# A change to a kernel

A Trainium2 kernel in Tile for eight cores. Each change is traced through the code before it is run; then its result is given, and at the end why.

## The inputs

From the reference program:

~~~python
kernel_name = 'mk_seq_preln_d1_jaxref_r8_c1e600'
_drawn_inputs = setup_float32
def setup_float32(seed: int=0):
    np.random.seed(seed)
    _w = jnp.asarray
    def _L0_attn_setup():
        import jax, jax.numpy as jnp
        import numpy as np
        import math
        N_HEADS = 16
        def _rope_tables(seq_len, head_dim):
            pos = jnp.arange(seq_len, dtype=jnp.float32)
            freqs = jnp.exp(jnp.arange(0, head_dim, 2, dtype=jnp.float32) * (-math.log(10000.0) / head_dim))
            angles = pos[:, None] * freqs[None, :]
            cos_emb = jnp.zeros((seq_len, head_dim), jnp.float32).at[:, 0::2].set(jnp.cos(angles))
            sin_emb = jnp.zeros((seq_len, head_dim), jnp.float32).at[:, 1::2].set(jnp.sin(angles))
            return (cos_emb, sin_emb)
        key = jax.random.key(0)
        ks = jax.random.split(key, 5)
        B, S, D = (2, 256, 128)
        scale = 1.0 / math.sqrt(D)
        return {'x': jax.random.normal(ks[0], (B, S, D), jnp.float32), 'Wq': jax.random.normal(ks[1], (D, D), jnp.float32) * scale, 'Wk': jax.random.normal(ks[2], (D, D), jnp.float32) * scale, 'Wv': jax.random.normal(ks[3], (D, D), jnp.float32) * scale, 'Wo': jax.random.normal(ks[4], (D, D), jnp.float32) * scale}
    _L0_attn_in = _L0_attn_setup()
    def _L0_ffn_setup():
        import jax, jax.numpy as jnp
        import numpy as np
        B, S, H, F, E = (4, 256, 128, 512, 8)
        key = jax.random.key(0)
        ks = jax.random.split(key, 8)
        s = 1.0 / np.sqrt(H)
        sf = 1.0 / np.sqrt(F)
        return {'x': jax.random.normal(ks[0], (B, S, H), jnp.float32), 'wr': jax.random.uniform(ks[1], (H, E), jnp.float32, -s, s), 'br': jax.random.uniform(ks[2], (E,), jnp.float32, -s, s), 'w1': jax.random.uniform(ks[3], (E, H, F), jnp.float32, -s, s), 'b1': jax.random.uniform(ks[4], (E, F), jnp.float32, -s, s), 'w2': jax.random.uniform(ks[5], (E, F, H), jnp.float32, -sf, sf), 'b2': jax.random.uniform(ks[6], (E, H), jnp.float32, -sf, sf)}
    _L0_ffn_in = _L0_ffn_setup()
    _d = {'L0_attn_x': _L0_attn_in['x'], 'L0_attn_Wq': _L0_attn_in['Wq'], 'L0_attn_Wk': _L0_attn_in['Wk'], 'L0_attn_Wv': _L0_attn_in['Wv'], 'L0_attn_Wo': _L0_attn_in['Wo'], 'L0_ffn_wr': _L0_ffn_in['wr'], 'L0_ffn_br': _L0_ffn_in['br'], 'L0_ffn_w1': _L0_ffn_in['w1'], 'L0_ffn_b1': _L0_ffn_in['b1'], 'L0_ffn_w2': _L0_ffn_in['w2'], 'L0_ffn_b2': _L0_ffn_in['b2']}
    _x0 = _d['L0_attn_x']
    _d['L0_attn_x'] = jax.random.normal(jax.random.fold_in(jax.random.key(0), 1), (4, 1024, 128), dtype=_x0.dtype)
    del _x0
    return _d
def setup_float32(seed=0):
    import zlib
    import numpy as np
    out = dict(_drawn_inputs(seed))
    spreads = {}
    factors = {'L0_ffn_b1': 3.119}
    for name, (base, spread) in spreads.items():
        noise = np.random.default_rng([zlib.crc32(name.encode()), seed]).standard_normal(out[name].shape)
        drawn = base * np.exp(spread * noise) if base else spread * noise
        out[name] = jnp.asarray(drawn.astype(out[name].dtype))
    for name, factor in factors.items():
        out[name] = (out[name] * factor).astype(out[name].dtype)
    return out
def setup_inputs():
    return {k: jnp.asarray(v).astype(jnp.bfloat16) for k, v in setup_float32(0).items()}
~~~

## The kernel

This version passes the check below. Lines that stand in the diff are not repeated here, as marked.

~~~python
import math
import ml_dtypes
import numpy as np
import concourse.bass as bass
from concourse import mybir
DT = mybir.dt
# ... lines 7 to 17 stand in the diff
    return {P + "x": (("core_a", "core_b"), None, None)}
def _tables():
    pos = np.arange(S, dtype=np.float64)
    fr = np.exp(np.arange(0, HD, 2, dtype=np.float64) * (-math.log(10000.0) / HD))
    ang = pos[:, None] * fr[None, :]
    t = np.zeros((2, 128, 512), np.float64)
    for half in range(2):
        for q in range(NT):
            tok = half * 512 + np.arange(128) * NT + q
            cols = q * 128 + np.arange(128)
            for j in range(4):
                for i in range(4):
                    t[half, 32 * j + 2 * i, cols] = np.cos(ang[tok, i])
                    t[half, 32 * j + 2 * i + 1, cols] = -np.sin(ang[tok, i])
                t[half, 32 * j + 8, cols] = 1.0
    sel = np.zeros((128, 512), np.float32)
    for h in range(H):
        g, j = divmod(h, 4)
        for r in range(8):
            sel[h * 8 + 2 * (r // 2), g * 128 + 32 * j + r] = 1.0
    ident = np.eye(128, dtype=np.float32)
    cb = np.concatenate([sel, ident], 1).astype(ml_dtypes.bfloat16)
    bcol = np.zeros((128, 1), np.float32)
    for j in range(4):
        bcol[32 * j + 8] = 1.0
    iota = np.tile(np.arange(8, dtype=np.float32)[None], (128, 1))
    cf = np.concatenate([bcol, iota, ident], 1).astype(np.float32)
    return t.astype(np.float16), cb, cf
def kernel(tc, ins, outs):
    nc = tc.nc
    tab_np, cb_np, cf_np = _tables()
    tab_d = nc.inline_tensor(tab_np, name="rope_tab")
    cb_d = nc.inline_tensor(cb_np, name="const_bf")
# ... lines 51 to 64 stand in the diff
        cb = kp.tile([128, 640], BF, name="cb")
# ... lines 66 to 194 stand in the diff
                n = len(grp)
# ... lines 196 to 364 stand in the diff
~~~

## The check

Each version is built for the chip and then run in the instruction-level simulator with its race detector on. The run must end, and the outputs must be finite and agree with the reference within bounds. A version can fail by a data race, a semaphore race, a deadlock, NaN or inf, wrong values, a read of memory that it has not written, or a refusal by the build. The simulator fills memory that was never written with NaN and refuses most reads of bytes that still belong to an earlier tile. Tile gives a tile its slot at its first write; tiles of one tag take their slots in the order in which the code first writes them, while other ready work may be reordered; a deadlock over slots is found when the kernel is built.

## Change 1, to the kernel above

~~~diff
--- before.py
+++ after.py
@@ -7,11 +7,11 @@
 A = mybir.AluOpType
 AF = mybir.ActivationFunctionType
 AX = mybir.AxisListType.X
+ENG = mybir.EngineType
 BF, F32, F16 = DT.bfloat16, DT.float32, DT.float16
 S, D, H, HD, E, F = 1024, 128, 16, 8, 8, 512
 EPS = 1e-5
 NT = 4
-QB = 256
 P = "L0_attn_"
 G = "L0_ffn_"
 def input_shard_spec():
@@ -51,14 +51,27 @@
     cf_d = nc.inline_tensor(cf_np, name="const_f32")
     x_d = ins[P + "x"]
     out = outs[0]
+    V = nc.vector
     with (
         tc.sbuf_pool(name="keep", bufs=1) as kp,
         tc.sbuf_pool(name="work", bufs=2) as wp,
-        tc.sbuf_pool(name="pexp", bufs=6) as ep,
+        tc.sbuf_pool(name="pexp", bufs=4) as ep,
         tc.psum_pool(name="psc", bufs=2) as psc,
         tc.psum_pool(name="ppv", bufs=1) as ppv,
         tc.psum_pool(name="pms", bufs=1) as pms,
     ):
+        msb = pms.tile([128, 2, 256], F32, name="msb")
+        turn = [0]
+        def ms(shape, dt):
+            turn[0] ^= 1
+            ap = msb[: shape[0], turn[0], :]
+            if dt == BF:
+                ap = ap.bitcast(BF)
+            n = int(np.prod(shape[1:]))
+            ap = ap[:, :n]
+            if len(shape) == 3:
+                ap = ap.rearrange("p (a b) -> p a b", b=shape[2])
+            return ap
         half = nc.sync.partition_id() % 2
         xo = kp.tile([128, 8, 128], BF, name="xo")
         tab = kp.tile([128, 2, 512], F16, name="tab")
@@ -66,129 +79,177 @@
         cf = kp.tile([128, 137], F32, name="cf")
         wqk = kp.tile([128, 2, 128], BF, name="wqk")
         wvo = kp.tile([128, 2, 128], BF, name="wvo")
-        xr = x_d[0].rearrange("(h p q) d -> h p q d", h=2, q=NT)
-        hs = [half, 1 - half]
-        for s in range(2):
-            nc.sync.dma_start(out=xo[:, 4 * s : 4 * s + 4, :], in_=xr[bass.ds(hs[s], 1)].squeeze(0))
-        nc.scalar.dma_start(out=cb[:], in_=cb_d[:, :])
-        nc.scalar.dma_start(out=wqk[:, 0, :], in_=ins[P + "Wq"][:, :])
-        nc.scalar.dma_start(out=wqk[:, 1, :], in_=ins[P + "Wk"][:, :])
-        for s in range(2):
-            nc.sync.dma_start(out=tab[:, s, :], in_=tab_d[bass.ds(hs[s], 1)].squeeze(0))
-        nc.scalar.dma_start(out=wvo[:, 0, :], in_=ins[P + "Wv"][:, :])
-        nc.scalar.dma_start(out=wvo[:, 1, :], in_=ins[P + "Wo"][:, :])
-        nc.scalar.dma_start(out=cf[:], in_=cf_d[:, :])
-        sel, ident = cb[:, 0:512], cb[:, 512:640]
-        bcol, iota8, identf = cf[:, 0:1], cf[:, 1:9], cf[:, 9:137]
         w1 = kp.tile([128, E, F], BF, name="w1")
         w2 = kp.tile([128, 4, E, 128], BF, name="w2")
         wr = kp.tile([128, E], BF, name="wr")
         br = kp.tile([1, E], BF, name="br")
         b1 = kp.tile([E, F], BF, name="b1")
-        b2 = kp.tile([1, E * 128], BF, name="b2")
-        nc.sync.dma_start(out=wr[:], in_=ins[G + "wr"][:, :])
-        nc.sync.dma_start(out=br[:], in_=ins[G + "br"][:].unsqueeze(0))
-        nc.sync.dma_start(out=b1[:], in_=ins[G + "b1"][:, :])
-        nc.sync.dma_start(out=b2[:], in_=ins[G + "b2"][:, :].flatten().unsqueeze(0))
-        nc.sync.dma_start(out=w1[:], in_=ins[G + "w1"][:, :, :].rearrange("e h f -> h e f"))
-        w2r = ins[G + "w2"][:, :, :].rearrange("e (c f) h -> c f e h", c=4)
-        for c in range(4):
-            nc.sync.dma_start(out=w2[:, c], in_=w2r[c])
-        vsp = kp.tile([128, 8, H, 32], BF, name="vsp")
-        nc.gpsimd.memset(vsp[:], 0.0)
-        nc.gpsimd.memset(vsp[:, :, :, 8:9], 1.0)
+        b2 = kp.tile([E, 128], BF, name="b2")
+        xr = x_d[0].rearrange("(h p q) d -> h p q d", h=2, q=NT)
+        hs = [half, 1 - half]
+        sel, ident = cb[:, 0:512], cb[:, 512:640]
+        bcol, iota8, identf = cf[:, 0:1], cf[:, 1:9], cf[:, 9:137]
+        with tc.manual_schedule(engines={ENG.SP}):
+            for s in range(2):
+                nc.sync.dma_start(out=xo[:, 4 * s : 4 * s + 4, :], in_=xr[bass.ds(hs[s], 1)].squeeze(0))
+            for s in range(2):
+                nc.sync.dma_start(out=tab[:, s, :], in_=tab_d[bass.ds(hs[s], 1)].squeeze(0))
+            nc.sync.dma_start(out=cf[:], in_=cf_d[:, :])
+            nc.sync.dma_start(out=wvo[:, 1, :], in_=ins[P + "Wo"][:, :])
+            nc.sync.dma_start(out=wr[:], in_=ins[G + "wr"][:, :])
+            nc.sync.dma_start(out=br[:], in_=ins[G + "br"][:].unsqueeze(0))
+            nc.sync.dma_start(out=b1[:], in_=ins[G + "b1"][:, :])
+            nc.sync.dma_start(out=b2[:], in_=ins[G + "b2"][:, :])
+            nc.sync.dma_start(out=w1[:], in_=ins[G + "w1"][:, :, :].rearrange("e h f -> h e f"))
+            w2r = ins[G + "w2"][:, :, :].rearrange("e (c f) h -> c f e h", c=4)
+            for c in range(4):
+                nc.sync.dma_start(out=w2[:, c], in_=w2r[c])
         epsc = kp.tile([128, 1], F32, name="epsc")
         nc.gpsimd.memset(epsc[:], EPS)
-        mhalf = kp.tile([128, 2], F32, name="mhalf")
+        scr = kp.tile([128, 1], F32, name="scr")
+        vsp = kp.tile([128, 8, H, 9], BF, name="vsp")
+        nc.gpsimd.memset(vsp[:], 1.0)
+        mhalf = kp.tile([128, 4], F32, name="mhalf")
         nc.gpsimd.memset(mhalf[:], -0.5)
         ones_f = kp.tile([1, 128], F32, name="ones_f")
         nc.gpsimd.memset(ones_f[:], 1.0)
-        ones_b = kp.tile([1, 128], BF, name="ones_b")
-        nc.gpsimd.memset(ones_b[:], 1.0)
-        wts = kp.tile([128, 2, 512], BF, name="wts")
-        for m in range(2):
-            pw = psc.tile([128, 3, 512], F32, name="sc")
-            nc.tensor.matmul(pw[:, 0, :], lhsT=wqk[:, m, :], rhs=sel, start=True, stop=True)
-            nc.scalar.activation(wts[:, m, :], pw[:, 0, :], AF.Copy)
-        wvoT = kp.tile([128, 2, 128], BF, name="wvoT")
-        pw = ppv.tile([128, 2, 128], F32, name="pv")
-        for m in range(2):
-            nc.tensor.matmul(pw[:, m, :], lhsT=wvo[:, m, :], rhs=ident, start=True, stop=True)
-        nc.scalar.activation(wvoT[:], pw[:], AF.Copy)
-        wrf = kp.tile([128, E], F32, name="wrf")
-        nc.gpsimd.tensor_copy(wrf[:], wr[:])
-        brf = kp.tile([1, E], F32, name="brf")
-        nc.gpsimd.tensor_copy(brf[:], br[:])
         xnT = kp.tile([128, 8, 128], BF, name="xnT")
-        for s in range(2):
-            st = wp.tile([128, 4, 6], F32, name="st")
-            for q in range(4):
-                nc.vector.bn_stats(st[:, q, :], xo[:, 4 * s + q, :])
-            m2 = wp.tile([128, 4], F32, name="m2")
-            d2 = wp.tile([128, 4], F32, name="d2")
-            v2 = wp.tile([128, 4], F32, name="v2")
-            nc.vector.tensor_tensor(d2[:], st[:, :, 1], st[:, :, 4], A.subtract)
-            nc.vector.tensor_tensor(v2[:], st[:, :, 2], st[:, :, 5], A.add)
-            nc.vector.tensor_tensor(d2[:], d2[:], d2[:], A.mult)
-            nc.vector.scalar_tensor_tensor(v2[:], d2[:], 32.0, v2[:], A.mult, A.add)
-            sd = wp.tile([128, 4], F32, name="sd")
-            nc.scalar.activation(sd[:], v2[:], AF.Sqrt, scale=1.0 / 128, bias=epsc[:])
-            nc.vector.tensor_tensor(m2[:], st[:, :, 1], st[:, :, 4], A.add)
-            nc.vector.tensor_scalar(m2[:], m2[:], 0.5, None, A.mult)
-            rs = wp.tile([128, 4], F32, name="rs")
-            nc.vector.reciprocal(rs[:], sd[:])
-            xn = wp.tile([128, 4, 128], BF, name="xn")
-            for q in range(4):
-                nc.vector.tensor_scalar(
-                    xn[:, q, :], xo[:, 4 * s + q, :], m2[:, q : q + 1], rs[:, q : q + 1], A.subtract, A.mult
-                )
-            pt = psc.tile([128, 4, 128], BF, name="sc")
-            for q in range(4):
-                nc.tensor.transpose(pt[:, q, :], xn[:, q, :], ident)
-            nc.scalar.activation(xnT[:, 4 * s : 4 * s + 4, :], pt[:], AF.Copy)
+        xnTf = xnT[:].rearrange("p q t -> p (q t)")
         ksp = kp.tile([128, 4, 1024], BF, name="ksp")
         qsp = kp.tile([128, 4, 512], BF, name="qsp")
-        def proj_qk(g):
-            for m, s in ((0, 0), (1, 0), (1, 1)):
-                pp = pms.tile([128, 512], F32, name="ms")
-                nc.tensor.matmul(
-                    pp[:],
-                    lhsT=wts[:, m, g * 128 : g * 128 + 128],
-                    rhs=xnT[:, 4 * s : 4 * s + 4, :].rearrange("p q t -> p (q t)"),
-                    start=True,
-                    stop=True,
+        wts = kp.tile([128, 2, 512], BF, name="wts")
+        wvoT = kp.tile([128, 2, 128], BF, name="wvoT")
+        wrf = kp.tile([128, E], F32, name="wrf")
+        brf = kp.tile([1, E], F32, name="brf")
+        def rope(m, g, src, s, c0, n):
+            if m == 0:
+                V.tensor_tensor(qsp[:, g, c0 : c0 + n], src, tab[:, 0, c0 : c0 + n], A.mult)
+            else:
+                V.scalar_tensor_tensor(
+                    ksp[:, g, s * 512 + c0 : s * 512 + c0 + n], src, bcol, tab[:, s, c0 : c0 + n], A.add, A.mult
                 )
-                if m == 0:
-                    nc.vector.tensor_tensor(qsp[:, g, :], pp[:], tab[:, 0, :], A.mult)
-                else:
-                    nc.vector.scalar_tensor_tensor(
-                        ksp[:, g, s * 512 : s * 512 + 512], pp[:], bcol, tab[:, s, :], A.add, A.mult
-                    )
-        def proj_v():
-            for s in range(2):
-                pp = pms.tile([128, 4, 128], F32, name="ms")
+        def proj(m, g, dst, s, c0, n):
+            nc.tensor.matmul(
+                dst,
+                lhsT=wts[:, m, g * 128 : g * 128 + 128],
+                rhs=xnTf[:, s * 512 + c0 : s * 512 + c0 + n],
+                start=True,
+                stop=True,
+            )
+        with tc.manual_schedule(engines={ENG.PE, ENG.Activation}):
+            nc.scalar.dma_start(out=wqk[:, 0, :], in_=ins[P + "Wq"][:, :])
+            nc.scalar.dma_start(out=cb[:], in_=cb_d[:, :])
+            nc.scalar.dma_start(out=wqk[:, 1, :], in_=ins[P + "Wk"][:, :])
+            nc.scalar.dma_start(out=wvo[:, 0, :], in_=ins[P + "Wv"][:, :])
+            nc.scalar.activation(scr[:], epsc[:], AF.Sqrt)
+            pw = psc.tile([128, 3, 512], F32, name="sc")
+            for m in range(2):
+                nc.tensor.matmul(pw[:, m, :], lhsT=wqk[:, m, :], rhs=sel, start=True, stop=True)
+                nc.scalar.activation(wts[:, m, :], pw[:, m, :], AF.Copy)
+            nc.tensor.matmul(pw[:, 2, 0:128], lhsT=wvo[:, 0, :], rhs=ident, start=True, stop=True)
+            st = kp.tile([128, 8, 6], F32, name="st")
+            m2 = kp.tile([128, 8], F32, name="m2")
+            d2 = kp.tile([128, 8], F32, name="d2")
+            v2 = kp.tile([128, 8], F32, name="v2")
+            rs = kp.tile([128, 8], F32, name="rs")
+            nb = kp.tile([128, 4], F32, name="nb")
+            xn = kp.tile([128, 8, 128], BF, name="xn")
+            def stats(s):
+                r = slice(4 * s, 4 * s + 4)
                 for q in range(4):
-                    nc.tensor.matmul(pp[:, q, :], lhsT=xnT[:, 4 * s + q, :], rhs=wvoT[:, 0, :], start=True, stop=True)
-                nc.vector.tensor_copy(
-                    vsp[:, 4 * s : 4 * s + 4, :, 0:8], pp[:].rearrange("p q (h r) -> p q h r", r=8)
-                )
-        proj_qk(0)
-        proj_v()
-        ctxq = {}
-        def attention(b):
-            ctxq[b] = wp.tile([128, 2, 128], BF, name="ctxq")
-            units = [(g, m, j) for g in range(4) for m in range(4) for j in range(4)]
-            groups = [units[i : i + 3] for i in range(0, len(units), 3)]
-            state = {}
+                    V.bn_stats(st[:, 4 * s + q, :], xo[:, 4 * s + q, :])
+                V.tensor_tensor(d2[:, r], st[:, r, 1], st[:, r, 4], A.subtract)
+                V.tensor_tensor(v2[:, r], st[:, r, 2], st[:, r, 5], A.add)
+                V.tensor_tensor(d2[:, r], d2[:, r], d2[:, r], A.mult)
+                V.scalar_tensor_tensor(v2[:, r], d2[:, r], 32.0, v2[:, r], A.mult, A.add)
+                V.tensor_tensor(m2[:, r], st[:, r, 1], st[:, r, 4], A.add)
+                V.tensor_scalar(m2[:, r], m2[:, r], 0.5, None, A.mult)
+            def norm(q, eng):
+                eng.tensor_scalar(xn[:, q, :], xo[:, q, :], m2[:, q : q + 1], rs[:, q : q + 1], A.subtract, A.mult)
+            stats(0)
+            sd = kp.tile([128, 4], F32, name="sd")
+            nc.scalar.activation(sd[:], v2[:, 0:4], AF.Sqrt, scale=1.0 / 128, bias=epsc[:])
+            nc.scalar.activation(scr[:], epsc[:], AF.Exp)
+            V.reciprocal(rs[:, 0:4], sd[:])
+            pt = ms([128, 4, 128], BF)
+            for q in range(4):
+                norm(q, V)
+                nc.tensor.transpose(pt[:, q, :], xn[:, q, :], ident)
+            V.tensor_copy(xnT[:, 0:2, :], pt[:, 0:2, :])
+            nc.scalar.activation(xnT[:, 2:4, :], pt[:, 2:4, :], AF.Copy)
+            pj = psc.tile([128, 3, 512], F32, name="sc")
+            proj(0, 0, pj[:, 1, 0:128], 0, 0, 128)
+            proj(1, 0, pj[:, 0, :], 0, 0, 512)
+            proj(0, 1, pj[:, 1, 128:256], 0, 0, 128)
+            proj(1, 1, pj[:, 2, :], 0, 0, 512)
+            rope(0, 0, pj[:, 1, 0:128], 0, 0, 128)
+            rope(1, 0, pj[:, 0, :], 0, 0, 512)
+            rope(0, 1, pj[:, 1, 128:256], 0, 0, 128)
+            rope(1, 1, pj[:, 2, :], 0, 0, 512)
+            nc.scalar.activation(wvoT[:, 0, :], pw[:, 2, 0:128], AF.Copy)
+            def pre_steps():
+                stats(1)
+                ve = wp.tile([128, 4], F32, name="ve4")
+                V.tensor_scalar(ve[:], v2[:, 4:8], 1.0 / 128, EPS, A.mult, A.add)
+                nc.gpsimd.tensor_tensor(rs[:, 4:8], ve[:], mhalf[:], A.pow)
+                def vproj(s):
+                    for hh in range(2):
+                        pp = ms([128, 2, 128], F32)
+                        for q in range(2):
+                            k = 4 * s + 2 * hh + q
+                            nc.tensor.matmul(pp[:, q, :], lhsT=xnT[:, k, :], rhs=wvoT[:, 0, :], start=True, stop=True)
+                        V.tensor_copy(
+                            vsp[:, 4 * s + 2 * hh : 4 * s + 2 * hh + 2, :, 0:8],
+                            pp.rearrange("p q (h r) -> p q h r", r=8),
+                        )
+                vproj(0)
+                for q in range(4, 8):
+                    norm(q, V)
+                yield
+                pt = ms([128, 4, 128], BF)
+                for q in range(4):
+                    nc.tensor.transpose(pt[:, q, :], xn[:, 4 + q, :], ident)
+                V.tensor_copy(xnT[:, 4:8, :], pt)
+                for g in range(2):
+                    for c in range(2):
+                        pp = ms([128, 256], F32)
+                        proj(1, g, pp, 1, c * 256, 256)
+                        rope(1, g, pp, 1, c * 256, 256)
+                yield
+                vproj(1)
+                yield
+                for g in (2, 3):
+                    pp = ms([128, 128], F32)
+                    proj(0, g, pp, 0, 0, 128)
+                    rope(0, g, pp, 0, 0, 128)
+                    for s in range(2):
+                        for c in range(2):
+                            pp = ms([128, 256], F32)
+                            proj(1, g, pp, s, c * 256, 256)
+                            rope(1, g, pp, s, c * 256, 256)
+                            yield
+                pp = ms([128, 128], F32)
+                nc.tensor.matmul(pp, lhsT=wvo[:, 1, :], rhs=ident, start=True, stop=True)
+                V.tensor_copy(wvoT[:, 1, :], pp)
+                nc.gpsimd.tensor_copy(wrf[:], wr[:])
+                nc.gpsimd.tensor_copy(brf[:], br[:])
+                for g in range(4):
+                    for c0, n in ((128, 128), (256, 256)):
+                        pp = ms([128, n], F32)
+                        proj(0, g, pp, 0, c0, n)
+                        rope(0, g, pp, 0, c0, n)
+                    yield
+            pvt = {}
+            ctxq = [kp.tile([128, 128], BF, name=f"ctxq{b}") for b in range(4)]
             def qk(grp):
                 sc = psc.tile([128, 3, 512], F32, name="sc")
-                for a in range(2):
-                    for u, (g, m, j) in enumerate(grp):
-                        kt = 2 * m + a
+                for a in range(4):
+                    for u, (b, g, m, j) in enumerate(grp):
+                        kt = 4 * m + a
                         nc.tensor.matmul(
-                            sc[:, u, a * 256 : a * 256 + 256],
+                            sc[:, u, a * 128 : a * 128 + 128],
                             lhsT=ksp[32 * j : 32 * j + 9, g, kt * 128 : kt * 128 + 128],
-                            rhs=qsp[32 * j : 32 * j + 9, g, b * 256 : b * 256 + 256],
+                            rhs=qsp[32 * j : 32 * j + 9, g, b * 128 : b * 128 + 128],
                             start=True,
                             stop=True,
                         )
@@ -196,169 +257,194 @@
                 pe = ep.tile([128, 3, 512], BF, name="pe")
                 nc.scalar.activation(pe[:, :n, :], sc[:, :n, :], AF.Exp, scale=1.0 / math.sqrt(HD))
                 return pe
-            def pv(grp, pe):
-                for gg in sorted({g for g, _, _ in grp}):
-                    for a in range(2):
-                        for u, (g, m, j) in enumerate(grp):
-                            if g != gg:
-                                continue
-                            kt = 2 * m + a
-                            if kt == 0 and j == 0:
-                                state["pv"] = ppv.tile([128, 256], F32, name="pv")
-                            nc.tensor.matmul(
-                                state["pv"][32 * j : 32 * j + 32, :],
-                                lhsT=vsp[:, kt, 4 * g + j, :],
-                                rhs=pe[:, u, a * 256 : a * 256 + 256],
-                                start=kt == 0,
-                                stop=kt == 7,
-                                skip_group_check=True,
-                            )
-                    if (gg, 3, 3) in grp:
-                        finish(gg)
-            def finish(g):
-                cu = wp.tile([128, 256], BF, name="cu")
-                nc.vector.tensor_copy(cu[:], state["pv"][:])
-                pt = pms.tile([128, 2, 4, 32], BF, name="ms")
-                for t in range(2):
-                    nc.tensor.transpose(
-                        pt[:, t].rearrange("p j r -> p (j r)"), cu[:, t * 128 : t * 128 + 128], ident
-                    )
-                rc = wp.tile([128, 2, 4, 1], F32, name="rc")
-                nc.vector.reciprocal(rc[:], pt[:, :, :, 8:9])
-                nc.vector.tensor_tensor(
-                    ctxq[b][:, :, g * 32 : g * 32 + 32].rearrange("p t (j r) -> p t j r", r=8),
-                    pt[:, :, :, 0:8],
-                    rc[:].to_broadcast([128, 2, 4, 8]),
+            def normctx(b, h0, h1):
+                n = h1 - h0
+                rc = wp.tile([128, n, 1], F32, name="rc")
+                V.reciprocal(rc[:], pvt[b][:, h0:h1, 8:9])
+                V.tensor_tensor(
+                    ctxq[b][:, h0 * 8 : h1 * 8].rearrange("p (j r) -> p j r", r=8),
+                    pvt[b][:, h0:h1, 0:8],
+                    rc[:].to_broadcast([128, n, 8]),
                     A.mult,
                 )
-            prev = None
-            for i, grp in enumerate(groups):
-                pe = qk(grp)
-                if b == 0 and i in (1, 4, 7):
-                    proj_qk({1: 1, 4: 2, 7: 3}[i])
-                if prev is not None:
-                    pv(*prev)
-                prev = (grp, pe)
-            pv(*prev)
-        every = [kp.tile([128, 8, 256], BF, name=f"every{b}") for b in range(2)]
-        def ffn(b):
-            pt = pms.tile([128, 2, 128], BF, name="ms")
-            for t in range(2):
-                nc.tensor.transpose(pt[:, t, :], ctxq[b][:, t, :], ident)
-            cT = wp.tile([128, 2, 128], BF, name="cT")
-            nc.vector.tensor_copy(cT[:], pt[:])
-            py = pms.tile([128, 2, 128], F32, name="ms")
-            for t in range(2):
-                nc.tensor.matmul(py[:, t, :], lhsT=cT[:, t, :], rhs=wvoT[:, 1, :], start=True, stop=True)
-            x1 = wp.tile([128, 2, 128], F32, name="x1")
-            nc.vector.tensor_tensor(x1[:], py[:], xo[:, 2 * b : 2 * b + 2, :], A.add)
-            st = wp.tile([128, 2, 6], F32, name="st2")
-            mv = wp.tile([128, 2, 2], F32, name="mv")
-            for t in range(2):
-                nc.vector.bn_stats(st[:, t, :], x1[:, t, :])
-                nc.vector.bn_aggr(mv[:, t, :], st[:, t, :])
-            ve = wp.tile([128, 2], F32, name="ve")
-            nc.vector.tensor_scalar(ve[:], mv[:, :, 1], EPS, None, A.add)
-            rs = wp.tile([128, 2], F32, name="rs2")
-            nc.gpsimd.tensor_tensor(rs[:], ve[:], mhalf[:], A.pow)
-            xn = wp.tile([128, 2, 128], F32, name="xn2")
-            for t in range(2):
-                nc.vector.tensor_scalar(
-                    xn[:, t, :], x1[:, t, :], mv[:, t, 0:1], rs[:, t : t + 1], A.subtract, A.mult
-                )
-            px = pms.tile([128, 2, 128], F32, name="ms")
-            for t in range(2):
-                nc.tensor.transpose(px[:, t, :], xn[:, t, :], identf)
-            xTf = wp.tile([128, 2, 128], F32, name="xTf")
-            nc.vector.tensor_copy(xTf[:], px[:])
-            xTb = wp.tile([128, 2, 128], BF, name="xTb")
-            nc.gpsimd.tensor_copy(xTb[:], xTf[:])
-            pr = pms.tile([128, 2, E], F32, name="ms")
-            for t in range(2):
-                nc.tensor.matmul(pr[:, t, :], lhsT=xTf[:, t, :], rhs=wrf[:], start=True, stop=False)
-                nc.tensor.matmul(pr[:, t, :], lhsT=ones_f[:], rhs=brf[:], start=False, stop=True)
-            oh = wp.tile([128, 2, E], BF, name="oh")
-            ohf = wp.tile([128, 2, E], F32, name="ohf")
-            for t in range(2):
+            def pv(grp, pe):
+                for u, (b, g, m, j) in enumerate(grp):
+                    h = 4 * g + j
+                    first = b not in pvt
+                    if first:
+                        pvt[b] = ppv.tile([128, H, 9], F32, name="pv")
+                    for a in range(4):
+                        nc.tensor.matmul(
+                            pvt[b][:, h, :],
+                            lhsT=pe[:, u, a * 128 : a * 128 + 128],
+                            rhs=vsp[:, 4 * m + a, h, :],
+                            start=first and a == 0,
+                            stop=m == 1 and a == 3,
+                            skip_group_check=True,
+                        )
+                    if (g, m, j) == (3, 1, 3):
+                        normctx(b, 0 if b < 3 else 12, 16)
+                    if b == 3 and (g, m, j) == (2, 1, 3):
+                        normctx(b, 0, 12)
+            x1s = [kp.tile([128, 128], F32, name=f"x1_{b}") for b in range(4)]
+            ohs = [kp.tile([128, E], F32, name=f"oh_{b}") for b in range(4)]
+            hst = [kp.tile([128, 4, 128], F32, name=f"hst_{b}") for b in range(3)]
+            hT = [kp.tile([128, 4, 128], BF, name=f"hT_{b}") for b in range(4)]
+            ob = kp.tile([128, 4, 128], BF, name="ob")
+            def ffn1(b):
+                last = b == 3
+                pt = ms([128, 128], BF)
+                nc.tensor.transpose(pt, ctxq[b][:], ident)
+                cT = wp.tile([128, 128], BF, name="cT")
+                V.tensor_copy(cT[:], pt)
+                yield 1
+                py = ms([128, 128], F32)
+                nc.tensor.matmul(py, lhsT=cT[:], rhs=wvoT[:, 1, :], start=True, stop=True)
+                x1 = x1s[b]
+                V.tensor_tensor(x1[:], py, xo[:, b, :], A.add)
+                st2 = wp.tile([128, 6], F32, name="st2")
+                mv = wp.tile([128, 2], F32, name="mv")
+                V.bn_stats(st2[:], x1[:])
+                V.bn_aggr(mv[:], st2[:])
+                ve = wp.tile([128, 1], F32, name="ve")
+                V.tensor_scalar(ve[:], mv[:, 1:2], EPS, None, A.add)
+                r2 = wp.tile([128, 1], F32, name="r2")
+                nc.gpsimd.tensor_tensor(r2[:], ve[:], mhalf[:, 0:1], A.pow)
+                xn2 = wp.tile([128, 128], F32, name="xn2")
+                V.tensor_scalar(xn2[:], x1[:], mv[:, 0:1], r2[:], A.subtract, A.mult)
+                yield 2
+                yield 2
+                px = ms([128, 128], F32)
+                nc.tensor.transpose(px, xn2[:], identf)
+                xTf = wp.tile([128, 128], F32, name="xTf")
+                V.tensor_copy(xTf[:], px)
+                xTb = wp.tile([128, 128], BF, name="xTb")
+                nc.gpsimd.tensor_copy(xTb[:], xTf[:])
+                yield 1
+                pr = ms([128, E], F32)
+                nc.tensor.matmul(pr, lhsT=xTf[:], rhs=wrf[:], start=True, stop=False)
+                nc.tensor.matmul(pr, lhsT=ones_f[:], rhs=brf[:], start=False, stop=True)
                 m8 = wp.tile([128, 8], F32, name="m8")
                 i8 = wp.tile([128, 8], DT.uint32, name="i8")
-                nc.vector.max(m8[:], pr[:, t, :])
-                nc.vector.max_index(i8[:], m8[:], pr[:, t, :])
-                nc.vector.tensor_scalar(oh[:, t, :], iota8, i8[:, 0:1], None, A.is_equal)
-            nc.vector.tensor_copy(ohf[:], oh[:])
-            po = pms.tile([E, 2, 128], F32, name="ms")
-            for t in range(2):
-                nc.tensor.matmul(po[:, t, :], lhsT=oh[:, t, :], rhs=ident, start=True, stop=True)
-            ohT = wp.tile([E, 256], BF, name="ohT")
-            nc.vector.tensor_copy(ohT[:], po[:].rearrange("p t q -> p (t q)"))
-            xm = wp.tile([128, E, 2, 128], BF, name="xm")
-            for c in range(4):
-                pm = pms.tile([128, 2, 2, 128], F32, name="ms")
-                for e2 in range(2):
-                    for t in range(2):
-                        e = 2 * c + e2
+                V.max(m8[:], pr)
+                V.max_index(i8[:], m8[:], pr)
+                oh = wp.tile([128, E], BF, name="oh")
+                V.tensor_scalar(oh[:], iota8, i8[:, 0:1], None, A.is_equal)
+                nc.gpsimd.tensor_copy(ohs[b][:], oh[:])
+                yield 1
+                xm = wp.tile([128, E, 128], BF, name="xm")
+                for c in range(2):
+                    pm = ms([128, 4, 128], BF)
+                    for e in range(4):
+                        nc.tensor.transpose(
+                            pm[:, e, :], oh[:, 4 * c + e : 4 * c + e + 1].to_broadcast([128, 128]), ident
+                        )
+                    V.tensor_tensor(
+                        xm[:, 4 * c : 4 * c + 4, :], pm, xTb[:].unsqueeze(1).to_broadcast([128, 4, 128]), A.mult
+                    )
+                    yield 1
+                po = ms([E, 128], BF)
+                nc.tensor.transpose(po, oh[:], ident)
+                ohT = wp.tile([E, 128], BF, name="ohT")
+                V.tensor_copy(ohT[:], po)
+                yield 1
+                pb = ms([128, 128], F32)
+                nc.tensor.matmul(pb, lhsT=ohT[:], rhs=b2[:], start=True, stop=True)
+                V.tensor_tensor(x1[:], pb, x1[:], A.add)
+                for c2 in range(2):
+                    ph = ms([128, 2, 128], F32)
+                    for c in range(2):
+                        fc = 2 * c2 + c
+                        for e in range(E):
+                            nc.tensor.matmul(
+                                ph[:, c, :],
+                                lhsT=w1[:, e, fc * 128 : fc * 128 + 128],
+                                rhs=xm[:, e, :],
+                                start=e == 0,
+                                stop=False,
+                            )
+                            if e in (2, 5):
+                                yield 0
                         nc.tensor.matmul(
-                            pm[:, e2, t, :],
-                            lhsT=oh[:, t, e : e + 1].to_broadcast([128, 128]),
-                            rhs=ident,
-                            start=True,
-                            stop=True,
-                        )
-                nc.vector.tensor_tensor(
-                    xm[:, 2 * c : 2 * c + 2].rearrange("p e t q -> p e (t q)"),
-                    pm[:].rearrange("p e t q -> p e (t q)"),
-                    xTb[:].rearrange("p t q -> p (t q)").unsqueeze(1).to_broadcast([128, 2, 256]),
-                    A.mult,
-                )
-            hT = wp.tile([128, 4, 256], BF, name="hT")
-            for c2 in range(2):
-                ph = pms.tile([128, 2, 256], F32, name="ms")
-                for c in range(2):
-                    fc = 2 * c2 + c
-                    for e in range(E):
-                        nc.tensor.matmul(
-                            ph[:, c, :],
-                            lhsT=w1[:, e, fc * 128 : fc * 128 + 128],
-                            rhs=xm[:, e].rearrange("p t q -> p (t q)"),
-                            start=e == 0,
-                            stop=False,
-                        )
-                    nc.tensor.matmul(
-                        ph[:, c, :], lhsT=b1[:, fc * 128 : fc * 128 + 128], rhs=ohT[:], start=False, stop=True
-                    )
-                nc.scalar.activation(hT[:, 2 * c2 : 2 * c2 + 2, :], ph[:], AF.Gelu)
-            ob = wp.tile([128, 2, 128], BF, name="ob")
-            for t in range(2):
-                acc = x1[:, t, :]
+                            ph[:, c, :], lhsT=b1[:, fc * 128 : fc * 128 + 128], rhs=ohT[:], start=False, stop=True
+                        )
+                        yield 0
+                    if last:
+                        nc.scalar.activation(hT[b][:, 2 * c2 : 2 * c2 + 2, :], ph, AF.Gelu)
+                    else:
+                        V.tensor_copy(hst[b][:, 2 * c2 : 2 * c2 + 2, :], ph)
+            def ffn2(b):
+                pf = psc.tile([128, 3, 512], F32, name="sc")
+                acc = x1s[b][:]
                 for eh in range(2):
-                    pf = pms.tile([128, 4, 128], F32, name="ms")
-                    pff = pf[:].rearrange("p e h -> p (e h)")
                     for c in range(4):
                         nc.tensor.matmul(
-                            pff,
-                            lhsT=hT[:, c, t * 128 : t * 128 + 128],
+                            pf[:, eh, :],
+                            lhsT=hT[b][:, c, :],
                             rhs=w2[:, c, 4 * eh : 4 * eh + 4, :].rearrange("p e h -> p (e h)"),
                             start=c == 0,
-                            stop=False,
-                        )
-                    nc.tensor.matmul(pff, lhsT=ones_b[:], rhs=b2[:, eh * 512 : eh * 512 + 512], start=False, stop=True)
+                            stop=c == 3,
+                        )
+                        yield
                     for e4 in range(4):
                         e = 4 * eh + e4
-                        last = e == E - 1
-                        nxt = ob[:, t, :] if last else wp.tile([128, 128], F32, name="acc")[:]
-                        nc.vector.scalar_tensor_tensor(
-                            nxt, pf[:, e4, :], ohf[:, t, e : e + 1], acc, A.mult, A.add
+                        nxt = ob[:, b, :] if e == E - 1 else wp.tile([128, 128], F32, name="acc")[:]
+                        V.scalar_tensor_tensor(
+                            nxt, pf[:, eh, e4 * 128 : e4 * 128 + 128], ohs[b][:, e : e + 1], acc, A.mult, A.add
                         )
                         acc = nxt
-            with tc.collective(replica_groups=[list(range(8))], shared_outs=[every[b][:]], sems=1) as cc:
-                (recv,) = cc.sems
-                inc = cc.remote_dma_broadcast_einops(
-                    every[b][:], ob[:].rearrange("p t d -> p (t d)"), remote_sem=recv, repeat="R p f -> S p R f"
-                )
-                cc.wait_inc(recv, inc if isinstance(inc, int) else 16, acquire=[every[b][:]])
+            units = []
+            for b in range(4):
+                order = [(0, 0), (1, 0), (0, 1), (1, 1), (2, 0), (2, 1), (3, 0), (3, 1)] if b == 0 else [
+                    (g, m) for g in range(4) for m in range(2)
+                ]
+                units += [(b, g, m, j) for g, m in order for j in range(4)]
+            groups = [units[i : i + 3] for i in range(0, len(units), 3)]
+            pend = [pre_steps()]
+            def fill():
+                while pend:
+                    try:
+                        next(pend[0])
+                        return
+                    except StopIteration:
+                        pend.pop(0)
+            started = set()
+            pes = [qk(groups[0])]
+            fill()
+            pes.append(qk(groups[1]))
+            fill()
+            for i, grp in enumerate(groups):
+                if i >= 1 and i + 1 < len(groups):
+                    pes.append(qk(groups[i + 1]))
+                pv(grp, pes[i])
+                for b in range(3):
+                    if b in pvt and b not in started and (b, 3, 1, 3) in grp:
+                        started.add(b)
+                        pend.append(ffn1(b))
+                fill()
+            while pend:
+                fill()
+            for b in range(3):
+                nc.scalar.activation(hT[b][:], hst[b][:], AF.Gelu)
+            def f2all():
+                for b in range(3):
+                    yield from ffn2(b)
+            f2 = f2all()
+            for k in ffn1(3):
+                for _ in range(2 * k):
+                    next(f2, None)
+            for _ in f2:
+                pass
+            evA = kp.tile([128, 8, 384], BF, name="evA")
+            evB = kp.tile([128, 8, 128], BF, name="evB")
             dst = out[:, :, :].flatten().rearrange("(r p q) -> p r q", r=8, p=128)
-            nc.sync.dma_start(out=dst[:, :, b * 256 : b * 256 + 256], in_=every[b][:])
-        attention(0)
-        ffn(0)
-        attention(1)
-        ffn(1)
+            def exchange(ev, src, c0, n):
+                with tc.collective(replica_groups=[list(range(8))], shared_outs=[ev[:]], sems=1) as cc:
+                    (recv,) = cc.sems
+                    inc = cc.remote_dma_broadcast_einops(ev[:], src, remote_sem=recv, repeat="R p f -> S p R f")
+                    cc.wait_inc(recv, inc if isinstance(inc, int) else 16, acquire=[ev[:]])
+                nc.sync.dma_start(out=dst[:, :, c0 : c0 + n], in_=ev[:])
+            exchange(evA, ob[:, 0:3, :].rearrange("p t d -> p (t d)"), 0, 384)
+            for _ in ffn2(3):
+                pass
+            exchange(evB, ob[:, 3, :], 384, 128)
~~~

### Trace

1. Hunks in diff order.
 - Constants: `ENG` is added and `QB` dropped.
 - Pools: `pexp` goes to 4 bufs. `msb` is one PSUM tile [128,2,256] F32, and `ms()` hands out its two halves in turn.
 - Loads: SP loads sit in a manual schedule, and `b2` becomes [E,128].
 - Setup: `vsp` is [128,8,16,9], filled with 1.0. `mhalf` is 4 wide, and `ones_b` is gone.
 - Projections: `rope`/`proj` write column ranges of `qsp` and `ksp`. A short preamble does g 0 and 1; the generator `pre_steps` does the rest.
 - Attention: query blocks become 128 wide, b 0..3. `qk` writes three banks, and `pv` accumulates into `pvt[b]`, tag `pv`.
 - FFN: generators `ffn1` and `ffn2`, with `pf` in tag `sc`.
 - Driver: `fill()` advances `pend[0]` by one yield. Two exchanges, `evA` and `evB`.

2. PSUM space. `psc` has 2 × 3 banks, `ppv` 1 (16·9·4 = 576 B per partition), and `pms` 1 (2·256·4 = 2048 B). The sum is 8 banks, which fits.

3. The two halves of `msb` share one bank. Can PE write one half while Vector reads the other? It is one tile, so the framework serializes two engines on the same bank within a tensor. The Trainium skill's PSUM page says that a start clears written-bits over the whole bank in the quadrants written. So is any accumulation in `msb` open across another start? `ph[:, 0]` finishes its nine matmuls before `ph[:, 1]` starts. Across the `yield 0` points only `pend[0]` runs, so no other `ms()` user enters; `ffn2` and `qk` use tag `sc`. `pr` has its two matmuls adjacent. PE is in manual order, so the groups stay whole.

4. `pv` bits. Only `start=first and a == 0` clears. The output covers all 128 partitions, so all bits of the bank are clear for the other heads, whose first matmul overwrites. For b = 0, head 0 takes kt 0..3 in m = 0 and adds kt 4..7 in m = 1, with no second start in between. Group 10 (units 30, 31, 32) runs `normctx(0)` after unit 31 and only then creates `pvt[1]`, so the single `pv` slot is free in order.

5. `qk` row tiles. Units of one group have distinct `j` and distinct banks `u`, so two row tiles of one group never meet in a bank. Between groups, the `sc` slot is released by the Exp read. Slots go to `pw`, `pj`, group 0, and so on. Group 0 needs `pw` read by `activation(wvoT[:, 0, :], pw[:, 2, 0:128])`, which precedes the first Exp on ACT. No cycle there.

6. Who writes `ksp` and `qsp` before each read? `ksp = kp.tile([128, 4, 1024], BF, name="ksp")` has no memset. The preamble writes `ksp` g 0,1, columns 0..511, and `qsp` g 0,1, columns 0..127. Numbering the `pre_steps` segments by yield:
 - 1: `stats(1)`, `vproj(0)`, norms.
 - 2: transposes, `ksp` g 0,1, s = 1.
 - 3: `vproj(1)`.
 - 4: `qsp` g2, columns 0..127, and `ksp` g2 columns 0..255.
 - 5, 6, 7: `ksp` g2 at 256, 512, 768.
 - 8: `qsp` g3 and `ksp` g3 columns 0..255.
 - 9, 10, 11: `ksp` g3 at 256, 512, 768.
 - 12..15: the remaining `qsp` columns, g 0..3.
 The yield of 4..11 stands inside `for c in range(2)`, so one 256-column piece is one segment.

7. When does the driver run them? Segment 1 follows `qk(groups[0])`, and segment 2 follows `qk(groups[1])`. Trip i = 0 issues no `qk` and runs segment 3. Trip i ≥ 1 issues `qk(groups[i + 1])` first and then, at its end, `fill()` runs segment i + 3. So `groups[k]`, issued at trip k − 1, comes after segments up to k + 1 only.

8. Units for b = 0: (0,0) 0–3, (1,0) 4–7, (0,1) 8–11, (1,1) 12–15, (2,0) 16–19, (2,1) 20–23, (3,0) 24–27, (3,1) 28–31. First trips and middle:
 - Group 2 (6, 7, 8) needs segment 2 and has up to 3.
 - Group 5 (15, 16, 17) needs 4 and 5, has up to 6.
 - Group 6 (18, 19, 20) needs 6 and 7, has up to 7, with nothing to spare.
 - Group 8 (24, 25, 26) needs 8 and 9, has up to 9, again exactly.

9. Group 9 is units 27, 28, 29, that is (3,0,3), (3,1,0), (3,1,1). It is issued at trip i = 8, before that trip's `fill()`, with segments up to 10 done. For m = 1, `kt = 4 * m + a` reaches 6 and 7, so `lhsT=ksp[32 * j : 32 * j + 9, g, kt * 128 : kt * 128 + 128]` reads g = 3, columns 768..1023. Their only writer is `rope(1, g, pp, s, c * 256, 256)` with g = 3, s = 1, c = 1, which is segment 11. It is issued after this `qk`. Could the framework reorder the write first? Dependencies follow the order of the code, so the later write becomes a write after read and waits for the matmul. The manual PE order also puts that segment's `proj` after this `qk`. The bytes are unwritten on every schedule.

10. Group 10 (30, 31, 32), at trip 9, has segments up to 11. Unit 32 is (1,0,0,0) and reads `qsp[..., 0, 128:256]`, which segment 12 writes. This is a second read before any write. Group 11 (33–35) has 12 and is served; later groups of b = 1 find segments 13..15 in time.

11. Remaining places. `ffn1(0)` is appended at i = 10, after `pre_steps` in `pend`, so `wvoT[:, 1]`, `wrf` and `brf` come first. `hst` is written by `ffn1(0..2)` before the Gelu, since `while pend: fill()` drains them. `evA` and `evB` have separate semaphores. `acc` is a chain over two slots. None shows an earlier failure.

12. Weighing. Steps 9 and 10 give reads of never-written columns of `ksp` and `qsp`, certain on every schedule; the first is met in group 9 of the first query block. The NaN there would go through Exp into the sums, but the root and first event is the unwritten read. The forecast is failure by a read of memory that was never written, with NaN as its consequence.

Verdict before the run: it reads memory that it has not written, or goes out of bounds (chance of passing: 4 in 100).

### Result

The version read memory that it had not written, or went out of bounds.

~~~text
concourse.bass_interp.WorkerFailure: Worker process crashed during simulation: 1 (exit code 1), 2 (exit code 1), 3 (exit code 1), 4 (exit code 1), 5 (exit code 1), 6 (exit code 1), 7 (exit code 1), 8 (exit code 1)
Worker 1 raised RuntimeError: Attempt to read data for sbuf tensor ksp_155 (id: 24) accessed memory that's uninitialized
(The other workers' errors are in this exception's `raised`, and on stderr.)
~~~

## Why change 1 failed

Another version passed the same check. Against the failing version:

~~~diff
--- before.py
+++ after.py
@@ -227,7 +227,7 @@
                             pp = ms([128, 256], F32)
                             proj(1, g, pp, s, c * 256, 256)
                             rope(1, g, pp, s, c * 256, 256)
-                            yield
+                        yield
                 pp = ms([128, 128], F32)
                 nc.tensor.matmul(pp, lhsT=wvo[:, 1, :], rhs=ident, start=True, stop=True)
                 V.tensor_copy(wvoT[:, 1, :], pp)
~~~

The message names `ksp`, and the deciding rule is the code's own issue order. `pre_steps()` advances one `yield` per `fill()`. With `yield` inside `for c in range(2)`, g = 2 and 3 take eight segments, 4 to 11. From trip 1 on, `pes.append(qk(groups[i + 1]))` comes before that trip's `fill()`, so group k follows segments up to k + 1.

Group 9 is units 27 to 29. Units 28 and 29, (3,1,0) and (3,1,1), read at `kt = 4 * m + a` = 6 and 7, columns 768 to 1023 of g = 3. Segment 11 alone writes these, and only segments up to 10 have been issued. `ksp` has no memset, so the simulator refuses the read. The message gives no columns; this is the first such read found by counting.

The repair's outdented `yield` makes one segment per (g, s): 4 to 7. Group 9 now needs segment 7, and `qsp` for b = 1, g = 0 moves from segment 12 to 8. This cures the order.

A chip would be harmed too (not run): PE follows the listed order and would score those keys from whatever bytes lay there. The earlier passing kernel projected each g whole in `proj_qk`, well ahead of its first use.

The trace in hindsight. Step 9 decided it, on the counts of steps 6 to 8, which recount correctly. Step 5 is false in "precedes the first Exp on ACT": `nc.scalar.activation(scr[:], epsc[:], AF.Exp)` comes earlier than the `wvoT` copy; that copy precedes the first attention Exp, so the absence of a cycle stands. The result settles the `ksp` read. Step 10's second fault, unit 32 in group 10 reading `qsp` before segment 12, is not shown by the message, which names only `ksp`. The passing version does not have it: there segment 8 writes those columns and group 10 follows segments up to 11. No step rested on left-out lines.

To carry over. When projections are split into generator steps interleaved with their consumers, number the yields and, for each consumer group, compare the last step issued before it with the last step that writes any columns it reads. Include the consumer that is issued one group ahead.
